# A change to a kernel

A Trainium2 kernel in Tile. Each change is traced through the code before it is run; then its result is given, and at the end why.

## The inputs

From the reference program:

~~~python
kernel_name = 'mk_metaformer_d4_conv_nhwc128_228c95'
~~~

The reference program's inputs, by name, type and shape:

~~~text
x: float32 [4, 64, 128, 128]
L0_conv_k_spec: float32 [1, 8, 16, 9, 2]
L0_conv_k_sw: float32 [1, 8]
L0_conv_k_sb: float32 [8]
L0_conv_q_spec: float32 [1, 8, 16, 9, 2]
L0_conv_q_sw: float32 [1, 8]
L0_conv_q_sb: float32 [8]
L0_conv_v_spec: float32 [1, 8, 16, 9, 2]
L0_conv_v_sw: float32 [1, 8]
L0_conv_v_sb: float32 [8]
L0_conv_p_spec: float32 [8, 1, 32, 17, 2]
L0_conv_p_sw: float32 [8, 1]
L0_conv_p_sb: float32 [1]
L0_conv_m1_spec: float32 [1, 1, 32, 17, 2]
L0_conv_m1_sw: float32 [1, 1]
L0_conv_m1_sb: float32 [1]
L0_conv_m2_spec: float32 [1, 1, 32, 17, 2]
L0_conv_m2_sw: float32 [1, 1]
L0_conv_m2_sb: float32 [1]
L0_conv_n1_g: float32 [1]
L0_conv_n1_b: float32 [1]
L0_conv_an_g: float32 [1]
L0_conv_an_b: float32 [1]
L0_conv_n2_g: float32 [1]
L0_conv_n2_b: float32 [1]
L0_conv_mo_g: float32 [1]
L0_conv_mo_b: float32 [1]
L0_ffn_W: float32 [128, 128]
L0_ffn_V: float32 [128, 128]
L0_ffn_gamma: float32 [128]
L0_ffn_beta: float32 [128]
L1_conv_enc_w: float32 [256, 128]
L1_conv_enc_b: float32 [256]
L1_conv_dec_w: float32 [128, 256]
L1_conv_dec_b: float32 [128]
L1_ffn_router_w: float32 [128, 8]
L1_ffn_router_b: float32 [8]
L1_ffn_expert_w: float32 [8, 128, 128]
L1_ffn_expert_b: float32 [8, 128]
L2_conv_ln_g: float32 [64]
L2_conv_ln_b: float32 [64]
L2_conv_in_proj_w: float32 [256, 64]
L2_conv_conv_w: float32 [128, 1, 4]
L2_conv_conv_b: float32 [128]
L2_conv_x_proj_w: float32 [36, 128]
L2_conv_dt_proj_w: float32 [128, 4]
L2_conv_dt_proj_b: float32 [128]
L2_conv_A_log: float32 [128, 16]
L2_conv_D: float32 [128]
L2_conv_out_proj_w: float32 [64, 128]
L2_conv_fc1_w: float32 [512, 128]
L2_conv_fc1_b: float32 [512]
L2_conv_fc2_w: float32 [128, 512]
L2_conv_fc2_b: float32 [128]
L2_ffn_W: float32 [128, 128]
L2_ffn_V: float32 [128, 128]
L2_ffn_gamma: float32 [128]
L2_ffn_beta: float32 [128]
L3_conv_gcn_weight: float32 [1024, 1024]
L3_conv_gcn_bias: float32 [1024]
L3_conv_gcn_q_w: float32 [256, 1024]
L3_conv_gcn_q_b: float32 [256]
L3_conv_gcn_k_w: float32 [256, 1024]
L3_conv_gcn_k_b: float32 [256]
L3_conv_gcn_v_w: float32 [1024, 1024]
L3_conv_gcn_v_b: float32 [1024]
L3_conv_q_w: float32 [256, 1024]
L3_conv_q_b: float32 [256]
L3_conv_k_w: float32 [256, 1024]
L3_conv_k_b: float32 [256]
L3_conv_v_w: float32 [1024, 1024]
L3_conv_v_b: float32 [1024]
L3_ffn_gate_w: float32 [64, 128]
L3_ffn_gate_b: float32 [64]
L3_ffn_weight1: float32 [64, 129, 512]
L3_ffn_weight2: float32 [64, 513, 128]
~~~

## The kernel

This version passes the check below. Parts that the changes do not touch are left out, as marked.

~~~python
import math
from contextlib import ExitStack
import numpy as np
import concourse.bass as bass
import concourse.tile as tile
from concourse import mybir
from concourse.masks import make_identity
F32 = mybir.dt.float32
I32 = mybir.dt.int32
# ... lines 10 to 15 stand in the diff
PSUM = bass.MemoryType.PSUM
DRAM = bass.MemoryType.DRAM
P = 128
B, H, W, C = 4, 64, 128, 128
NI = B * H
class Env:
    def __init__(self, ctx, tc):
        self.tc, self.nc = tc, tc.nc
        nc = self.nc
        pool = ctx.enter_context(tc.tile_pool(name="env", bufs=1))
        self.cells = pool
        self.scratch = ctx.enter_context(tc.tile_pool(name="scratch", bufs=4))
        self.ident = pool.tile([P, P], F32, name="ident")
        make_identity(nc, self.ident)
        self.mean_w = pool.tile([P, P], F32, name="mean_w")
        nc.vector.memset(self.mean_w, 1.0 / P)
        self.eps5 = pool.tile([P, 1], F32, name="eps5")
        nc.vector.memset(self.eps5, 1e-5)
        self.eps6 = pool.tile([P, 1], F32, name="eps6")
        nc.vector.memset(self.eps6, 1e-6)
def rsqrt(env, out, var, eps):
    nc = env.nc
    p, n = out.shape
    v = env.scratch.tile([P, 32], F32, name="rsqrt_v")[0:p, 0:n]
    t = env.scratch.tile([P, 32], F32, name="rsqrt_t")[0:p, 0:n]
    nc.vector.tensor_scalar(v, var, eps[0:p], None, ALU.add)
    nc.scalar.activation(out, v, AF.Sqrt)
    nc.vector.reciprocal(out, out)
# ... lines 44 to 47 left out
def row_stats(env, pool, x, n, tag):
    nc = env.nc
    st = pool.tile([P, n, 6], F32, name=tag + "_st")
    mv = pool.tile([P, n, 2], F32, name=tag + "_mv")
    for j in range(n):
        nc.vector.bn_stats(st[:, j, :], x[:, j, :])
        nc.vector.bn_aggr(mv[:, j, :], st[:, j, :])
    return mv
def layer_norm(env, pool, y, x, n, eps, tag):
    nc = env.nc
    mv = row_stats(env, pool, x, n, tag)
    rs = pool.tile([P, n], F32, name=tag + "_rs")
    rsqrt(env, rs, mv[:, :, 1], eps)
    for j in range(n):
        nc.vector.tensor_scalar(
            y[:, j, :], x[:, j, :], mv[:, j, 0:1], rs[:, j : j + 1], ALU.subtract, ALU.mult
        )
    return mv, rs
def image_stats(env, pool, psum, mv, n, tag):
    nc = env.nc
    mu = pool.tile([P, n], F32, name=tag + "_mu")
    var = pool.tile([P, n], F32, name=tag + "_var")
    d = pool.tile([P, n], F32, name=tag + "_d")
    ps = psum.tile([P, n], F32, name="stat")
    nc.tensor.matmul(ps, env.mean_w, mv[:, :, 0], start=True, stop=True)
    nc.vector.tensor_copy(mu, ps)
    nc.vector.tensor_sub(d, mv[:, :, 0], mu)
    nc.vector.tensor_mul(d, d, d)
    nc.vector.tensor_add(d, d, mv[:, :, 1])
    ps2 = psum.tile([P, n], F32, name="stat")
    nc.tensor.matmul(ps2, env.mean_w, d, start=True, stop=True)
    nc.vector.tensor_copy(var, ps2)
    return mu, var
def l0_constants():
# ... lines 82 to 85 left out
    th = 2 * np.pi * np.outer(n, kx) / 128
    fx = np.concatenate([np.cos(th), -np.sin(th)], 1) / 128
    k64 = np.arange(-32, 32)
    e = np.einsum("hk,wk->wh", np.exp(2j * np.pi * np.outer(np.arange(64), k64) / 64),
# ... lines 90 to 125 left out
def inverse_dft(nc, sb, psum, l1, l2, n, ex, ey, use):
    for t0 in range(0, n, 4):
        pz = psum.tile([34, 4, W], F32, name="pz")
# ... lines 129 to 133 left out
        pi = psum.tile([P, 4, C], F32, name="pi")
# ... lines 135 to 137 left out
def l0_conv(env, x, out, tscr, prm, cst):
    nc, tc = env.nc, env.tc
    KCH = ((0, 11), (11, 22), (22, 32))
    with ExitStack() as ctx:
        cp = ctx.enter_context(tc.tile_pool(name="l0cst", bufs=1))
# ... lines 143 to 166 left out
        low = [cp.tile([32, P, 34], F32, name="l1_%d" % g) for g in range(2)]
        mix = [cp.tile([P, P], F32, name="at2_%d" % g) for g in range(2)]
        with tc.tile_pool(name="l0modes", bufs=1) as mp:
# ... lines 170 to 181 left out
            with tc.tile_pool(name="l0w", bufs=1) as wp:
# ... lines 183 to 210 left out
                t0 = wp.tile([P, 1], F32, name="t0")
                nc.vector.tensor_copy(dc, sc["p_sb"])
                for h in range(8):
# ... lines 214 to 218 left out
                    pr, pi = p[:, :, :, 0], p[:, :, :, 1]
# ... lines 220 to 237 left out
            for g in range(2):
                i0 = g * P
                with ExitStack() as gctx:
# ... lines 241 to 245 left out
                    with tc.tile_pool(name="l0a", bufs=1) as ap, tc.tile_pool(name="l0b", bufs=2) as bp, tc.tile_pool(
# ... lines 247 to 252 left out
                            xt = bp.tile([P, NB, C], F32, name="xt")
# ... lines 254 to 271 left out
                                p1 = psum.tile([P, 192], F32, name="p1")
# ... lines 273 to 276 left out
                                p2 = psum.tile([64, 8, 64], F32, name="p2")
# ... lines 278 to 292 left out
                    with tc.tile_pool(name="l0a", bufs=1) as ap, tc.tile_pool(name="l0b", bufs=2) as bp, tc.tile_pool(
# ... lines 294 to 318 left out
                                pt = psum.tile([96, 3, P], F32, name="p1")
# ... lines 320 to 324 left out
                            psc = psum.tile([P, P], F32, name="p2")
# ... lines 326 to 350 left out
                            pt = psum.tile([P, P], F32, name="p1")
# ... lines 352 to 374 left out
                            pt = psum.tile([32, 4, P], F32, name="p1")
# ... lines 376 to 378 left out
                        pt = psum.tile([P, P], F32, name="p1")
# ... lines 380 to 382 left out
                        pt = psum.tile([P, P], F32, name="p1")
                        nc.tensor.transpose(pt, ah, env.ident)
                        nc.vector.scalar_tensor_tensor(at2, pt, acol, env.ident, ALU.mult, ALU.add)
        for g in range(2):
            i0 = g * P
            with tc.tile_pool(name="l0y", bufs=1) as yp:
                y = yp.tile([P, P, C], F32, name="y")
                with tc.tile_pool(name="l0t", bufs=1) as tp, tc.tile_pool(name="l0tp", bufs=3, space=PSUM) as psum:
# ... lines 391 to 394 left out
                        pm = psum.tile([P, 4, P], F32, name="pm")
# ... lines 396 to 400 left out
def l0_mixer(env, x, out, i0, y, l1, fx, fy, ex, ey, mw, sc):
    nc, tc = env.nc, env.tc
    NB = 16
    with tc.tile_pool(name="l0m", bufs=2) as sb, tc.tile_pool(name="l0s", bufs=2) as sm, tc.tile_pool(
# ... lines 405 to 409 left out
                p1 = psum.tile([P, 8, 64], F32, name="p1", bufs=1)
# ... lines 411 to 415 left out
                p2 = psum.tile([32, 8, 34], F32, name="p2", bufs=1)
# ... lines 417 to 449 left out
            xt = sb.tile([P, NB, C], F32, name="xt")
# ... lines 451 to 506 left out
def rnn_ffn(env, x, out, w, vt, gamma, beta):
    nc, tc = env.nc, env.tc
    T = H * W
    L, NCH = RNN_L, T // RNN_L
    with tc.tile_pool(name="rc", bufs=1) as cp, tc.tile_pool(name="rw", bufs=3) as sb:
        xn = cp.tile([P, B, T], F32, name="xn")
# ... lines 513 to 517 left out
        bt = cp.tile([P, 1], F32, name="bt")
# ... lines 519 to 521 left out
        st = cp.tile([P, NI // 4, 6], F32, name="st")
        bias = cp.tile([P, 1], F32, name="bias")
        start = cp.tile([P, B, NCH], F32, name="start")
        nc.vector.memset(start, 0.0)
        steps = xn.rearrange("p b (k l) -> p b k l", l=L)
        def inputs(psum, stats):
            for i in range(0, NI, 4):
                xt = sb.tile([P, 4, C], F32, name="xt")
                nc.sync.dma_start(xt, x[i : i + 4].rearrange("t w c -> w t c"))
                ln = sb.tile([P, 4, C], F32, name="ln")
# ... lines 532 to 542 left out
        def step(zp, t, prev, put):
            for b in range(0, B, 2):
                z = zp.tile([P, 2, NCH], F32, name="z")
                nc.tensor.matmul(z, wt, steps[:, b : b + 2, :, t], start=True, stop=prev is None)
                if prev is not None:
                    nc.tensor.matmul(z, vt_sb, prev(b), start=False, stop=True)
                put(z, b)
# ... lines 550 to 557 left out
        with tc.tile_pool(name="rp", bufs=2, space=PSUM) as psum:
# ... lines 559 to 562 left out
            mv = cp.tile([P, 2], F32, name="mv")
# ... lines 564 to 574 left out
        with tc.tile_pool(name="rz", bufs=4, space=PSUM) as zp:
# ... lines 576 to 578 left out
                def put(z, b):
                    if t < L - 1:
                        sigmoid(new[:, b : b + 2, :], z)
                    else:
                        sigmoid(start[:, b : b + 2, 1:NCH], z[:, :, 0 : NCH - 1])
# ... lines 584 to 605 left out
        xv = x.rearrange("(b h) w c -> h w b c", b=B)
        ov = out.rearrange("(b h) w c -> h w b c", b=B)
        with tc.tile_pool(name="rt", bufs=3, space=PSUM) as tp:
            for h in range(H):
                xt = sb.tile([P, B, C], F32, name="xt")
# ... lines 611 to 641 left out
def l1_sort(env, dscr, pk):
    nc, tc = env.nc, env.tc
    n = W * W
    with tc.tile_pool(name="sk", bufs=1) as kp, tc.tile_pool(name="st", bufs=3) as sb:
        for g in range(2):
            key = kp.tile([P, n], F32, name="key")
# ... lines 648 to 692 left out
NSORT = 8192
ROW0 = [n * (2 * W - 1 - n) // 2 for n in range(W)]
SEG, TIES = 256, 64
# ... lines 696 to 718 left out
def l1_ranks(env, dscr, pk, masks, tables):
# ... lines 720 to 723 left out
    with ExitStack() as ctx:
        kp = ctx.enter_context(tc.tile_pool(name="sk", bufs=1))
        mp = ctx.enter_context(tc.tile_pool(name="sm", bufs=3))
        sb = ctx.enter_context(tc.tile_pool(name="sb", bufs=2))
        psum = ctx.enter_context(tc.tile_pool(name="sp", bufs=1, space=PSUM))
# ... lines 729 to 742 left out
        first = kp.tile([P, 2], F32, name="first")
# ... lines 744 to 805 left out
            at = sb.tile([P, NSORT // SEG, 8], U32, name="at")
# ... lines 807 to 821 left out
            cp = sb.tile([P, NSORT // SEG, 8], I32, name="cp")
# ... lines 823 to 894 left out
        tiles = [[keys[0], keys[1]], [keys[2], keys[1]]]
# ... lines 896 to 908 left out
        pm = psum.tile([1, P], F32, name="pm")
# ... lines 910 to 921 left out
    yt = sb.tile([P, n, P], F32, name=tag + "T")
# ... lines 923 to 928 left out
def l1_distances(env, x, dscr):
    nc, tc = env.nc, env.tc
    with tc.tile_pool(name="dc", bufs=1) as cp, tc.tile_pool(name="ds", bufs=3) as sb, tc.tile_pool(
        name="dp", bufs=2, space=PSUM
    ) as psum:
# ... lines 934 to 936 left out
        for i in range(0, NI, 4):
            xt = sb.tile([P, 4, C], F32, name="xt")
            nc.sync.dma_start(xt, x[i : i + 4].rearrange("t w c -> w t c"))
            _, xT = normed_transposed(env, sb, psum, xt, 4, env.eps6, "xl")
# ... lines 941 to 947 left out
            pr = psum.tile([P, 4, P], F32, name="pr")
# ... lines 949 to 954 left out
def l1_layer(env, x, out, dscr, pk, masks, cv, ff, tables):
# ... lines 956 to 958 left out
    NB, E = 8, 8
    with tc.tile_pool(name="ec", bufs=1) as cp, tc.tile_pool(name="es", bufs=2) as sb, tc.tile_pool(
        name="ep", bufs=1, space=PSUM
    ) as psum, tc.tile_pool(name="ep2", bufs=2, space=PSUM) as ps2:
# ... lines 963 to 970 left out
        pm = psum.tile([P, C], F32, name="pl")
# ... lines 972 to 977 left out
        pm = psum.tile([P, C], F32, name="pl")
# ... lines 979 to 996 left out
        for i in range(0, NI, NB):
            xt = sb.tile([P, NB, C], F32, name="xt")
# ... lines 999 to 1001 left out
            half = rt.rearrange("p t m -> p (t m)").bitcast(I16).rearrange("p (t m s) -> p t m s", t=NB, s=2)
            above = sb.tile([P, NB, W], F32, name="above")
# ... lines 1004 to 1006 left out
            _, xT = normed_transposed(env, sb, ps2, xt, NB, env.eps6, "xl")
            nc.vector.tensor_add(xt, xt, cst.unsqueeze(1).to_broadcast([P, NB, C]))
            for j0 in range(0, NB, 4):
                pt = ps2.tile([P, 4, P], F32, name="pt")
                for j in range(4):
                    nc.tensor.matmul(pt[:, j, :], env.ident, below_t[:, j0 + j, :], start=True, stop=False)
                    nc.tensor.matmul(pt[:, j, :], above[:, j0 + j, :], env.ident, start=False, stop=True)
                wT = sb.tile([P, 4, P], F32, name="wT")
                nc.scalar.activation(wT, pt, AF.Ln, scale=1.0 / (W * W))
# ... lines 1016 to 1019 left out
                nc.vector.reciprocal(ws, pw)
# ... lines 1021 to 1024 left out
                nc.scalar.copy(v, pv)
                po = ps2.tile([P, 4, C], F32, name="pv")
                for j in range(4):
                    nc.tensor.matmul(po[:, j, :], wT[:, j, :], v[:, j, :], start=True, stop=True)
                for j in range(4):
                    xj = xt[:, j0 + j, :]
                    nc.vector.scalar_tensor_tensor(xj, po[:, j, :], ws[:, j : j + 1], xj, ALU.mult, ALU.add)
            _, xT = normed_transposed(env, sb, ps2, xt, NB, env.eps5, "xl")
# ... lines 1033 to 1036 left out
            nc.vector.tensor_add(e, pl, rb.unsqueeze(1).to_broadcast([P, NB, E]))
            mx = sb.tile([P, NB], F32, name="mx")
            nc.vector.tensor_reduce(mx, e, AX.X, ALU.max)
            nc.vector.tensor_sub(e, e, mx.unsqueeze(2).to_broadcast([P, NB, E]))
            nc.scalar.activation(e, e, AF.Exp)
            sm = sb.tile([P, NB], F32, name="sm")
            nc.vector.tensor_reduce(sm, e, AX.X, ALU.add)
            nc.vector.reciprocal(sm, sm)
            nc.vector.tensor_mul(e, e, sm.unsqueeze(2).to_broadcast([P, NB, E]))
            ei = e.unsqueeze(3).to_broadcast([P, NB, E, E])
            ej = e.unsqueeze(2).to_broadcast([P, NB, E, E])
# ... lines 1048 to 1051 left out
            nc.vector.tensor_mul(eq, eq, below.unsqueeze(1).to_broadcast([P, NB, E, E]))
# ... lines 1053 to 1056 left out
            nc.vector.scalar_tensor_tensor(g, rk, 1.5, e, ALU.is_lt, ALU.mult)
            nc.vector.tensor_reduce(sm, g, AX.X, ALU.add)
            nc.vector.reciprocal(sm, sm)
            nc.vector.tensor_mul(g, g, sm.unsqueeze(2).to_broadcast([P, NB, E]))
            for j0 in range(0, NB, 4):
                pg = psum.tile([E, 4, P], F32, name="pl")
                for j in range(4):
                    nc.tensor.transpose(pg[:, j, :], g[:, j0 + j, :], env.ident)
                gT = sb.tile([E, 4, P], F32, name="gT")
                nc.scalar.copy(gT, pg)
                pb = psum.tile([P, 4, C], F32, name="pb")
                for j in range(4):
                    nc.tensor.matmul(pb[:, j, :], gT[:, j, :], eb8, start=True, stop=True)
                nc.vector.tensor_add(xt[:, j0 : j0 + 4, :], xt[:, j0 : j0 + 4, :], pb)
                for j in range(j0, j0 + 4):
                    xj = xt[:, j, :]
                    for k in range(0, E, 4):
                        pe = ps2.tile([P, 4, C], F32, name="pv")
                        nc.tensor.matmul(pe, xT[:, j, :], ew[:, k : k + 4, :], start=True, stop=True)
                        for q in range(4):
                            nc.vector.scalar_tensor_tensor(
                                xj, pe[:, q, :], g[:, j, k + q : k + q + 1], xj, ALU.mult, ALU.add
                            )
            nc.gpsimd.dma_start(out[i : i + NB].rearrange("t w c -> w t c"), xt)
# ... lines 1081 to 1093 stand in the diff
            nc.sync.dma_start(t, src)
            return t
        half = cp.tile([P, P], F32, name="half")
        nc.vector.memset(half, 0.0)
        for b in range(2):
            nc.vector.memset(half[b * H : b * H + H, b * H : b * H + H], 1.0 / H)
        win = cp.tile([P, 2 * D], F32, name="win")
        lg = cp.tile([P, 1], F32, name="lg")
        lb = cp.tile([P, 1], F32, name="lb")
        for b in range(2):
            s = slice(b * H, b * H + H)
# ... lines 1105 to 1121 stand in the diff
        nc.scalar.activation(am, am, AF.Exp)
        nc.vector.tensor_scalar(am, am, -1.0, None, ALU.mult)
        dd = load("dd", [P, 1], prm["D"].unsqueeze(1))
        wo = load("wo", [P, H], prm["out_proj_wT"])
        f1 = load("f1", [P, F, P], prm["fc1_wT"].rearrange("c (k f) -> c k f", k=F))
# ... lines 1127 to 1248 stand in the diff
    nc.vector.tensor_reduce(m, e, AX.X, ALU.max)
    nc.vector.tensor_scalar(e, e, m, None, ALU.subtract)
    nc.scalar.activation(e, e, AF.Exp)
    nc.vector.tensor_reduce(m, e, AX.X, ALU.add)
    nc.vector.reciprocal(m, m)
    nc.vector.tensor_scalar(e, e, m, None, ALU.mult)
def l3_conv(env, x, out, prm):
    nc, tc = env.nc, env.tc
    PIX, G, KT, O = 1024, 32, 8, 2
    TOP = 2 * G // 3
    with ExitStack() as ctx:
        cp = ctx.enter_context(tc.tile_pool(name="gc", bufs=1))
        xl = [cp.tile([P, W, C], F32, name="xl%d" % g) for g in range(2)]
        gb = [cp.tile([P, P], F32, name="gb%d" % g) for g in range(2)]
        with ExitStack() as mctx:
            mp = mctx.enter_context(tc.tile_pool(name="gm", bufs=1))
            sb = mctx.enter_context(tc.tile_pool(name="gs", bufs=2))
            psum = mctx.enter_context(tc.tile_pool(name="gp", bufs=2, space=PSUM))
            poolT = mp.tile([P, KT, 2 * P], F32, name="poolT")
            for g in range(2):
                pooled = mp.tile([P, PIX], F32, name="pooled")
                for w0 in range(0, W, 4):
                    xw = xl[g][:, w0 : w0 + 4, :]
                    nc.sync.dma_start(xw, x[g * P : g * P + P, w0 : w0 + 4, :])
                    layer_norm(env, sb, xw, xw, 4, env.eps6, "ln")
                    nc.vector.tensor_reduce(
                        pooled[:, w0 * 8 : w0 * 8 + 32], xw.rearrange("p a (q b) -> p q a b", b=4), AX.XY, ALU.add
                    )
                nc.vector.tensor_scalar(pooled, pooled, 1.0 / 16, None, ALU.mult)
                for k in range(0, KT, 4):
                    pt = psum.tile([P, 4, P], F32, name="pa")
                    for j in range(4):
                        nc.tensor.transpose(pt[:, j, :], pooled[:, (k + j) * P : (k + j + 1) * P], env.ident)
                    nc.scalar.copy(poolT[:, k : k + 4, g * P : g * P + P], pt)
            preT = mp.tile([P, KT, P], F32, name="preT")
# ... lines 1284 to 1286 left out
            def column(name, n):
                t = mp.tile([P, n], F32, name=name)
                nc.sync.dma_start(t, prm[name].rearrange("(k p) -> p k", p=P))
                return t
            def weights(name, o0):
                wt = sb.tile([P, KT, O * P], F32, name="w256")
                nc.sync.dma_start(wt, prm[name].rearrange("(k p) o -> p k o", p=P)[:, :, o0 : o0 + O * P])
                return wt
            def project(name, src, n):
                wt = weights(name + "_wT", 0)
                bias = column(name + "_b", O)
                dst = mp.tile([P, O, n], F32, name=name)
                for o in range(O):
                    ps = psum.tile([P, n], F32, name="pa")
                    for k in range(KT):
                        nc.tensor.matmul(
                            ps, wt[:, k, o * P : o * P + P], src[:, k, :], start=(k == 0), stop=(k == KT - 1)
                        )
                    nc.scalar.activation(dst[:, o, :], ps, AF.Identity, bias=bias[:, o : o + 1])
                return dst
            row = mp.tile([P, PIX], F32, name="row")
            q = project("gcn_q", preT, P)
            k_ = project("gcn_k", preT, P)
            pa = psum.tile([P, P], F32, name="pa")
            for o in range(O):
                nc.tensor.matmul(pa, k_[:, o, :], q[:, o, :], start=(o == 0), stop=(o == O - 1))
            adj = mp.tile([P, G], F32, name="adj")
            for b in range(B):
                s = slice(b * G, b * G + G)
                nc.vector.tensor_copy(adj[s], pa[s, s])
            softmax_rows(env, mp, adj, G, "adj_m")
            below = mp.tile([P, PIX], F32, name="pooled").rearrange("p (i j) -> p i j", i=G)
# ... lines 1319 to 1321 left out
            ai = adj.unsqueeze(2).to_broadcast([P, G, G])
# ... lines 1323 to 1344 left out
            pa = psum.tile([P, P], F32, name="pa")
# ... lines 1346 to 1348 left out
            bias = column("gcn_v_b", KT)
            vT = mp.tile([P, KT, P], F32, name="vT")
            for p in range(KT):
                if p % O == 0:
                    wt = weights("gcn_v_wT", p * P)
                ps = psum.tile([P, P], F32, name="pa")
# ... lines 1355 to 1359 left out
            def wide(src, wname):
                for h in range(0, PIX, O * P):
                    wt = weights(wname, h)
                    ps = psum.tile([P, O * P], F32, name="pw")
# ... lines 1364 to 1369 left out
            bias = column("gcn_bias", KT)
            posT = mp.tile([P, KT, P], F32, name="vT")
            for k in range(KT):
                ps = psum.tile([P, P], F32, name="pa")
# ... lines 1374 to 1376 left out
            key = project("k", poolT, 2 * P)
# ... lines 1378 to 1383 left out
            for g in range(2):
                pa = psum.tile([P, P], F32, name="pa")
# ... lines 1386 to 1398 left out
                pa = psum.tile([P, P], F32, name="pa")
# ... lines 1400 to 1402 left out
                for h in range(2):
                    ps = psum.tile([P, 512], F32, name="pw")
# ... lines 1405 to 1410 left out
                pa = psum.tile([P, P], F32, name="pa")
# ... lines 1412 to 1415 left out
        with tc.tile_pool(name="go", bufs=3) as sb, tc.tile_pool(name="gop", bufs=4, space=PSUM) as psum:
            for g in range(2):
                for w0 in range(0, W, 8):
                    xt = sb.tile([P, 8, C], F32, name="xt")
                    nc.sync.dma_start(xt, x[g * P : g * P + P, w0 : w0 + 8, :])
                    for w in range(0, 8, 4):
                        ps = psum.tile([P, 4, C], F32, name="ps")
# ... lines 1423 to 1425 left out
def l3_ffn(env, x, out, prm):
    nc, tc = env.nc, env.tc
    E, K, T, KH = 64, 8, H * W, 4
    rows = x.rearrange("t w c -> (t w) c")
    with ExitStack() as ctx:
        cp = ctx.enter_context(tc.tile_pool(name="xc", bufs=1))
        sb = ctx.enter_context(tc.tile_pool(name="xs", bufs=2))
# ... lines 1433 to 1438 left out
        b1 = cp.tile([P, E, KH], F32, name="b1")
        b2 = cp.tile([P, C], F32, name="b2")
        for b in range(2):
            nc.sync.dma_start(b2[b * E : b * E + E], prm["weight2"][:, KH * P, :])
        with tc.tile_pool(name="xp", bufs=2, space=PSUM) as psum, tc.tile_pool(name="xq", bufs=1) as qp:
# ... lines 1444 to 1446 left out
                pt = psum.tile([P, E], F32, name="ps")
                nc.tensor.transpose(pt, b1r[:, k, :], env.ident[0:E, 0:E])
                nc.vector.tensor_copy(b1[:, :, k], pt)
            for g in range(2):
                lg = prob[g]
                for b in range(2):
                    for h in range(0, H, 4):
                        i = (2 * g + b) * H + h
                        xt = sb.tile([P, 4, C], F32, name="xt")
                        nc.sync.dma_start(xt, x[i : i + 4].rearrange("t w c -> w t c"))
                        _, xT = normed_transposed(env, sb, psum, xt, 4, env.eps5, "xl")
                        ps = psum.tile([E, 4 * P], F32, name="ps")
# ... lines 1459 to 1473 left out
                rest = qp.tile([P, T], F32, name="rest")
                nc.vector.match_replace(rest, top, lg, -1.0)
                nc.vector.scalar_tensor_tensor(lg, rest, 0.0, lg, ALU.is_lt, ALU.mult)
                at = sb.tile([P, K], I32, name="at")
# ... lines 1478 to 1481 left out
                xg = sb.tile([P, K, C], F32, name="xg")
# ... lines 1483 to 1492 left out
                pt = psum.tile([P, P], F32, name="ps")
# ... lines 1494 to 1496 left out
        NE = 4
        with tc.tile_pool(name="xw", bufs=3) as wp, tc.tile_pool(name="xwp", bufs=2, space=PSUM) as psum:
            for e0 in range(0, E, NE):
                w1 = wp.tile([P, NE, KH * P], F32, name="w1")
# ... lines 1501 to 1517 left out
                po = psum.tile([P, NE, B], F32, name="po")
# ... lines 1519 to 1524 left out
        with tc.tile_pool(name="xo", bufs=3) as op, tc.tile_pool(name="xop", bufs=3, space=PSUM) as psum:
# ... lines 1526 to 1537 left out
                            ps = psum.tile([P, 4, C], F32, name="ps")
# ... lines 1539 to 1545 left out
def metaformer(tc, a, out, cst):
    with ExitStack() as ctx:
        env = Env(ctx, tc)
        nc = tc.nc
        dp = ctx.enter_context(tc.tile_pool(name="dram", bufs=1, space=DRAM))
        state = [dp.tile([NI, W, C], F32, name="state%d" % i) for i in range(6)]
# ... lines 1552 to 1563 left out
        f0, f2 = part("L0_ffn_"), part("L2_ffn_")
# ... lines 1565 to 1596 left out
~~~

## The check

Each version is built for the chip and then run in the instruction-level simulator with its race detector on. The run must end, and the outputs must be finite and agree with the reference within bounds. A version can fail by a data race, a semaphore race, a deadlock, NaN or inf, wrong values, a read of memory that it has not written, or a refusal by the build. The simulator fills memory that was never written with NaN and refuses most reads of bytes that still belong to an earlier tile. Tile gives a tile its slot at its first write; tiles of one tag take their slots in the order in which the code first writes them, while other ready work may be reordered; a deadlock over slots is found when the kernel is built.

## Change 1, to the kernel above

~~~diff
--- before.py
+++ after.py
@@ -10,6 +10,7 @@
 U32 = mybir.dt.uint32
 I16 = mybir.dt.int16
 U8 = mybir.dt.uint8
+BF16 = mybir.dt.bfloat16
 AF = mybir.ActivationFunctionType
 ALU = mybir.AluOpType
 AX = mybir.AxisListType
@@ -1081,13 +1082,16 @@
 def l2_conv(env, x, out, prm):
     nc, tc = env.nc, env.tc
     D, S, R, F = 128, 16, 4, 4
-    NW = 4
+    NW, N = 4, 2 * S
     L = NW * C
+    HG = 4
+    LAG = 4
+    T = 2 * S
     with ExitStack() as ctx:
         cp = ctx.enter_context(tc.tile_pool(name="mc", bufs=1))
         sb = ctx.enter_context(tc.tile_pool(name="ms", bufs=2))
-        psum = ctx.enter_context(tc.tile_pool(name="mp", bufs=2, space=PSUM))
-        pbc = ctx.enter_context(tc.tile_pool(name="mb", bufs=3, space=PSUM))
+        pa = ctx.enter_context(tc.tile_pool(name="mp", bufs=2, space=PSUM))
+        pB = ctx.enter_context(tc.tile_pool(name="mb", bufs=2, space=PSUM))
         p1 = ctx.enter_context(tc.tile_pool(name="m1", bufs=1, space=PSUM))
         def load(name, shape, src):
             t = cp.tile(shape, F32, name=name)
@@ -1105,17 +1109,35 @@
             nc.sync.dma_start(win[s], prm["in_proj_wT"])
             nc.sync.dma_start(lg[s], prm["ln_g"].unsqueeze(1))
             nc.sync.dma_start(lb[s], prm["ln_b"].unsqueeze(1))
-        pb = psum.tile([P, 2], F32, name="pa")
+        pb = pa.tile([P, 2], F32, name="pa")
         for k in range(2):
             nc.tensor.matmul(pb[:, k : k + 1], win[0:H, k * D : k * D + D], lb[0:H], start=True, stop=True)
         bin_ = cp.tile([P, 2], F32, name="bin")
         nc.vector.tensor_copy(bin_, pb)
-        nc.vector.tensor_scalar(win, win, lg, None, ALU.mult)
+        nc.vector.tensor_scalar(win, win, lg, -1.0, ALU.mult, ALU.mult)
         cw = load("cw", [P, 4], prm["conv_w"].rearrange("d o k -> d (o k)"))
         cb = load("cb", [P, 1], prm["conv_b"].unsqueeze(1))
-        xp = load("xp", [P, R + 2 * S], prm["x_proj_wT"])
-        xr = cp.tile([P, 2 * S, P], F32, name="xr")
-        nc.vector.tensor_copy(xr, xp[:, R:].unsqueeze(2).to_broadcast([P, 2 * S, P]))
+        cwb = cp.tile([P, 4, P], F32, name="cwb")
+        nc.vector.tensor_copy(cwb, cw.unsqueeze(2).to_broadcast([P, 4, P]))
+        wconv = cp.tile([P, 4, D], F32, name="wconv")
+        for k in range(4):
+            pc = pa.tile([P, D], F32, name="pa")
+            nc.tensor.matmul(pc, cwb[:, k, :], env.ident, start=True, stop=True)
+            nc.vector.tensor_mul(wconv[:, k, :], win[:, 0:D], pc)
+        csum = cp.tile([P, 4], F32, name="csum")
+        nc.vector.tensor_copy(csum[:, 0:1], cw[:, 0:1])
+        for k in range(1, 4):
+            nc.vector.tensor_add(csum[:, k : k + 1], csum[:, k - 1 : k], cw[:, k : k + 1])
+        nc.vector.tensor_scalar(csum, csum, bin_[:, 0:1], None, ALU.mult)
+        nc.vector.tensor_add(cb, cb, csum[:, 3:4])
+        xp = cp.tile([P, 3 * N + R], F32, name="xp")
+        for k in range(3):
+            nc.sync.dma_start(xp[:, k * N : k * N + N], prm["x_proj_wT"][:, R:])
+        nc.sync.dma_start(xp[:, 3 * N :], prm["x_proj_wT"][:, 0:R])
+        pick = cp.tile([3 * N, N, P], BF16, name="pick")
+        for k in range(3):
+            q = slice(k * N, k * N + N)
+            nc.vector.tensor_copy(pick[q], env.ident[q, q].unsqueeze(2).to_broadcast([N, N, P]))
         dtw = load("dtw", [R, D], prm["dt_proj_wT"])
         dtb = load("dtb", [P, 1], prm["dt_proj_b"].unsqueeze(1))
         am = load("am", [P, S], prm["A_log"])
@@ -1127,122 +1149,293 @@
         b1 = load("b1", [P, F], prm["fc1_b"].rearrange("(k f) -> f k", k=F))
         f2 = load("f2", [P, F, C], prm["fc2_wT"].rearrange("(k f) c -> f k c", k=F))
         b2 = load("b2", [P, C], prm["fc2_b"].partition_broadcast(P))
+        minus1 = cp.tile([P, 1], F32, name="minus1")
+        nc.vector.memset(minus1, -1.0)
         state = [cp.tile([P, S], F32, name="state%d" % b) for b in range(2)]
-        for g in range(2):
+        chunks = [(g, w0) for g in range(2) for w0 in range(0, W, NW)]
+        boxes = [{} for _ in chunks]
+        turns = {}
+        def at(turn, *steps):
+            turns.setdefault(turn, []).extend(steps)
+        def base_table():
+            nc.scalar.preload_act_table_set("natural_log_exp_and_others")
+        def tile_of(box, key, shape, name=None, bufs=2, dt=F32, pool=None):
+            box[key] = (pool or sb).tile(shape, dt, name=name or key, bufs=bufs)
+            return box[key]
+        def norm(n, t0):
+            g, w0 = chunks[n]
+            x_ = boxes[n]
             xg = x[g * P : g * P + P]
-            last = [None, None]
-            for w0 in range(0, W, NW):
-                xt = sb.tile([P, NW, C], F32, name="xt")
-                nc.sync.dma_start(xt, xg[:, w0 : w0 + NW, :])
-                xc = sb.tile([P, NW, C], F32, name="xc")
-                layer_norm(env, sb, xc, xt, NW, env.eps6, "ln")
-                xn = xc.rearrange("p w c -> p (w c)")
-                pm = psum.tile([P, L], F32, name="pa")
-                nc.tensor.matmul(pm, half, xn, start=True, stop=True)
-                nc.vector.tensor_sub(xn, xn, pm)
-                sq = sb.tile([P, L], F32, name="sq")
-                nc.scalar.activation(sq, xn, AF.Square)
-                pm = psum.tile([P, L], F32, name="pa")
-                nc.tensor.matmul(pm, half, sq, start=True, stop=True)
-                v = sb.tile([P, L], F32, name="v")
-                nc.vector.tensor_scalar(v, pm, env.eps5, None, ALU.add)
-                nc.scalar.activation(sq, v, AF.Sqrt)
-                nc.vector.reciprocal(sq, sq)
-                t = sb.tile([P, L], F32, name="t")
-                nc.vector.tensor_mul(t, sq, sq)
-                nc.vector.tensor_mul(t, t, v)
-                nc.vector.tensor_scalar(t, t, -0.5, 1.5, ALU.mult, ALU.add)
-                nc.vector.tensor_mul(xn, xn, sq)
-                nc.vector.tensor_mul(xn, xn, t)
+            def start():
+                nc.sync.dma_start(tile_of(x_, "xt", [P, NW, C]), xg[:, w0 : w0 + NW, :])
+                tile_of(x_, "st", [P, NW, 6])
+                tile_of(x_, "mv", [P, NW, 2])
+            def stats(js):
+                for j in js:
+                    nc.vector.bn_stats(x_["st"][:, j, :], x_["xt"][:, j, :])
+                    nc.vector.bn_aggr(x_["mv"][:, j, :], x_["st"][:, j, :])
+            def var():
+                nc.vector.tensor_scalar(tile_of(x_, "v4", [P, NW]), x_["mv"][:, :, 1], env.eps6, None, ALU.add)
+            def root():
+                rs = tile_of(x_, "rs4", [P, NW])
+                nc.scalar.activation(rs, x_["v4"], AF.Ln)
+                nc.scalar.activation(rs, rs, AF.Exp, scale=-0.5)
+            def scale(js):
+                rs = x_["rs4"]
+                if 0 in js:
+                    t4, v4 = tile_of(x_, "t4", [P, NW]), x_["v4"]
+                    nc.vector.scalar_tensor_tensor(t4, rs, -0.5, rs, ALU.mult, ALU.mult)
+                    nc.vector.tensor_mul(t4, t4, v4)
+                    nc.vector.scalar_tensor_tensor(rs, t4, 1.5, rs, ALU.add, ALU.mult)
+                    tile_of(x_, "xn", [P, 3 + L], bufs=3)
+                for j in js:
+                    nc.vector.tensor_scalar(
+                        x_["xn"][:, 3 + j * C : 3 + j * C + C], x_["xt"][:, j, :], x_["mv"][:, j, 0:1],
+                        rs[:, j : j + 1], ALU.subtract, ALU.mult,
+                    )
+            def mean():
+                nc.tensor.matmul(tile_of(x_, "pm", [P, L], "pn", 1, pool=p1), half, x_["xn"][:, 3:], start=True, stop=True)
+            def centre():
+                nc.vector.tensor_sub(x_["xn"][:, 3:], x_["xn"][:, 3:], x_["pm"])
+            def square():
+                nc.scalar.activation(tile_of(x_, "sq", [P, L], bufs=1), x_["xn"][:, 3:], AF.Square)
+            def mean2():
+                nc.tensor.matmul(tile_of(x_, "pm", [P, L], "pn", 1, pool=p1), half, x_["sq"], start=True, stop=True)
+            def log():
+                nc.scalar.activation(tile_of(x_, "v", [P, L], bufs=1), x_["pm"], AF.Identity, bias=env.eps5)
+                nc.scalar.activation(tile_of(x_, "rs", [P, L], bufs=1), x_["v"], AF.Ln)
+            def exp():
+                nc.scalar.activation(x_["rs"], x_["rs"], AF.Exp, scale=-0.5)
+                nc.scalar.activation(tile_of(x_, "r2", [P, L], bufs=1), x_["rs"], AF.Square, scale=math.sqrt(0.5))
+            def newton1():
+                nc.gpsimd.tensor_tensor(x_["r2"], x_["r2"], x_["v"], ALU.mult)
+            def newton2():
+                nc.vector.scalar_tensor_tensor(x_["rs"], x_["r2"], -1.5, x_["rs"], ALU.add, ALU.mult)
+            def done():
+                xn = x_["xn"]
+                if w0 == 0:
+                    nc.gpsimd.memset(xn[:, 0:3], 0.0)
+                else:
+                    nc.gpsimd.tensor_copy(xn[:, 0:3], boxes[n - 1]["xn"][:, L : L + 3])
+                nc.gpsimd.tensor_tensor(xn[:, 3:], xn[:, 3:], x_["rs"], ALU.mult)
+            at(t0, start)
+            at(t0 + 14, lambda: stats((0, 1)))
+            at(t0 + 15, lambda: stats((2, 3)), var)
+            at(t0 + 17, root)
+            at(t0 + 18, lambda: scale((0, 1)))
+            at(t0 + 19, lambda: scale((2, 3)))
+            at(t0 + 20, mean)
+            at(t0 + 21, centre)
+            at(t0 + 22, square)
+            at(t0 + 23, mean2)
+            at(t0 + 24, log)
+            at(t0 + 25, exp)
+            at(t0 + 26, newton1)
+            at(t0 + 28, newton2)
+            at(t0 + 29, done)
+        def project(n, t0):
+            g, w0 = chunks[n]
+            x_ = boxes[n]
+            def load_res():
+                xg = x[g * P : g * P + P]
+                for b in range(2):
+                    res = tile_of(x_, "res%d" % b, [P, NW // 2, C], bufs=3)
+                    xv = xg[b * H : b * H + H].rearrange("h (q s) c -> s h q c", s=2)
+                    for s in range(2):
+                        nc.sync.dma_start(res[s * H : s * H + H], xv[s, :, w0 // 2 : w0 // 2 + NW // 2, :])
+            def conv(b):
+                hs = slice(b * H, b * H + H)
+                pc = tile_of(x_, "pc%d" % b, [P, L], "pa", pool=pa)
+                for k in range(4):
+                    nc.tensor.matmul(pc, wconv[hs, k, :], x_["xn"][hs, k : k + L], start=(k == 0), stop=(k == 3))
+                if w0 == 0:
+                    for t in range(3):
+                        nc.vector.tensor_sub(pc[:, t : t + 1], pc[:, t : t + 1], csum[:, 2 - t : 3 - t])
+            def silu():
+                for b in range(2):
+                    nc.scalar.activation(tile_of(x_, "xs%d" % b, [P, L]), x_["pc%d" % b], AF.Silu, bias=cb)
                 for b in range(2):
                     hs = slice(b * H, b * H + H)
-                    xv = xg[hs].rearrange("h (q s) c -> s h q c", s=2)
-                    ov = out[g * P + b * H : g * P + b * H + H].rearrange("h (q s) c -> s h q c", s=2)
-                    qs = slice(w0 // 2, w0 // 2 + NW // 2)
-                    res = sb.tile([P, NW // 2, C], F32, name="res")
-                    for s in range(2):
-                        nc.sync.dma_start(res[s * H : s * H + H], xv[s, :, qs, :])
-                    xi = sb.tile([P, 3 + L], F32, name="xi%d" % b)
-                    if w0 == 0:
-                        nc.vector.memset(xi[:, 0:3], 0.0)
-                    else:
-                        nc.vector.tensor_copy(xi[:, 0:3], last[b][:, L : L + 3])
-                    last[b] = xi
-                    pi = psum.tile([P, L], F32, name="pa")
-                    nc.tensor.matmul(pi, win[hs, 0:D], xn[hs], start=True, stop=True)
-                    nc.scalar.activation(xi[:, 3:], pi, AF.Identity, bias=bin_[:, 0:1])
-                    pz = psum.tile([P, L], F32, name="pa")
-                    nc.tensor.matmul(pz, win[hs, D:], xn[hs], start=True, stop=True)
-                    z = sb.tile([P, L], F32, name="z")
-                    nc.scalar.activation(z, pz, AF.Silu, bias=bin_[:, 1:2])
-                    xs = sb.tile([P, L], F32, name="xs")
-                    nc.vector.tensor_scalar(xs, xi[:, 0:L], cw[:, 0:1], None, ALU.mult)
-                    for k in range(1, 4):
-                        nc.vector.scalar_tensor_tensor(xs, xi[:, k : k + L], cw[:, k : k + 1], xs, ALU.mult, ALU.add)
-                    nc.scalar.activation(xs, xs, AF.Silu, bias=cb)
-                    pr = psum.tile([R, L], F32, name="pa")
-                    nc.tensor.matmul(pr, xp[:, 0:R], xs, start=True, stop=True)
-                    r = sb.tile([R, L], F32, name="r")
-                    nc.scalar.copy(r, pr)
-                    pu = psum.tile([P, L], F32, name="pa")
-                    nc.tensor.matmul(pu, dtw, r, start=True, stop=True)
-                    u = sb.tile([P, L], F32, name="u")
-                    nc.scalar.activation(u, pu, AF.Identity, bias=dtb)
-                    e = sb.tile([P, L], F32, name="e")
-                    nc.scalar.activation(e, u, AF.Abs)
-                    nc.scalar.activation(e, e, AF.Exp, scale=-1.0)
-                    w = sb.tile([P, L], F32, name="w")
-                    nc.vector.tensor_scalar(w, e, 1.0, None, ALU.add)
-                    lw = sb.tile([P, L], F32, name="lw")
-                    nc.scalar.activation(lw, w, AF.Ln)
-                    nc.vector.tensor_scalar(w, w, -1.0, 1e-30, ALU.add, ALU.add)
-                    nc.vector.reciprocal(w, w)
-                    nc.vector.scalar_tensor_tensor(lw, lw, 1e-30, w, ALU.add, ALU.mult)
-                    nc.vector.tensor_mul(lw, lw, e)
-                    dt = sb.tile([P, L], F32, name="dt")
-                    nc.vector.scalar_tensor_tensor(dt, u, 0.0, lw, ALU.max, ALU.add)
-                    dx = sb.tile([P, L], F32, name="dx")
-                    nc.vector.tensor_mul(dx, dt, xs)
-                    hist = sb.tile([P, S, L], F32, name="hist")
-                    py = p1.tile([P, L], F32, name="py")
-                    for s in range(S):
-                        da = sb.tile([P, L], F32, name="da", bufs=3)
-                        nc.scalar.activation(da, dt, AF.Exp, scale=am[:, s : s + 1])
-                        pB = pbc.tile([P, L], F32, name="pbc")
-                        nc.tensor.matmul(pB, xr[:, s, :], xs, start=True, stop=True)
-                        db = sb.tile([P, L], F32, name="db", bufs=3)
-                        nc.vector.tensor_mul(db, dx, pB)
-                        first = 0.0 if w0 == 0 else state[b][:, s : s + 1]
-                        nc.vector.tensor_tensor_scan(hist[:, s, :], da, db, first, ALU.mult, ALU.add)
-                        pC = pbc.tile([P, L], F32, name="pbc")
-                        nc.tensor.matmul(pC, xr[:, S + s, :], xs, start=True, stop=True)
-                        nc.vector.tensor_mul(db, hist[:, s, :], pC)
-                        nc.tensor.matmul(py, env.ident, db, start=(s == 0), stop=(s == S - 1))
-                    nc.vector.tensor_copy(state[b], hist[:, :, L - 1])
-                    y = sb.tile([P, L], F32, name="y")
-                    nc.vector.scalar_tensor_tensor(y, xs, dd, py, ALU.mult, ALU.add)
-                    nc.vector.tensor_mul(y, y, z)
-                    po = psum.tile([P, NW, H], F32, name="pa")
-                    for j in range(NW):
-                        nc.tensor.matmul(po[:, j, :], y[:, j * C : j * C + C], wo, start=True, stop=True)
-                    o = sb.tile([P, NW * H], F32, name="o")
-                    nc.scalar.copy(o, po.rearrange("c w h -> c (w h)"))
-                    pf = p1.tile([P, F, NW * H], F32, name="pf")
+                    pz = tile_of(x_, "pz%d" % b, [P, L], "pa", pool=pa)
+                    nc.tensor.matmul(pz, win[hs, D:], x_["xn"][hs, 3:], start=True, stop=True)
+                for b in range(2):
+                    nc.scalar.activation(
+                        tile_of(x_, "z%d" % b, [P, L]), x_["pz%d" % b], AF.Silu, bias=bin_[:, 1:2]
+                    )
+                base_table()
+            def bcr(b):
+                ps = tile_of(x_, "ps%d" % b, [3 * N + R, L], "pa", pool=pa)
+                nc.tensor.matmul(ps, xp, x_["xs%d" % b], start=True, stop=True)
+                nc.scalar.copy(tile_of(x_, "bt%d" % b, [3 * N, L], dt=BF16), ps[0 : 3 * N])
+                nc.scalar.copy(tile_of(x_, "r%d" % b, [R, L], bufs=1), ps[3 * N :])
+            def rest(b):
+                nc.vector.tensor_sub(
+                    tile_of(x_, "rest%d" % b, [2 * N, L], bufs=1), x_["ps%d" % b][0 : 2 * N], x_["bt%d" % b][0 : 2 * N]
+                )
+            def middle(b):
+                nc.scalar.copy(x_["bt%d" % b][0 : 2 * N], x_["rest%d" % b])
+            def low(b):
+                bt = x_["bt%d" % b]
+                nc.gpsimd.tensor_tensor(bt[0:N], x_["rest%d" % b][0:N], bt[0:N], ALU.subtract)
+            def steps(b):
+                pu = tile_of(x_, "pu%d" % b, [P, L], "pa", pool=pa)
+                nc.tensor.matmul(pu, dtw, x_["r%d" % b], start=True, stop=True)
+            def parts(b):
+                pu = x_["pu%d" % b]
+                nc.scalar.activation(tile_of(x_, "e%d" % b, [P, L], bufs=1), pu, AF.Abs, bias=dtb)
+                nc.scalar.activation(tile_of(x_, "up%d" % b, [P, L], bufs=1), pu, AF.Relu, bias=dtb)
+            def exp(b):
+                nc.scalar.activation(x_["e%d" % b], x_["e%d" % b], AF.Exp, scale=-1.0)
+            def one_more(b):
+                w = tile_of(x_, "w%d" % b, [P, L], bufs=1)
+                nc.scalar.activation(w, x_["e%d" % b], AF.Identity, bias=1.0)
+                nc.scalar.activation(tile_of(x_, "w1%d" % b, [P, L], "w1", 1), w, AF.Identity, bias=minus1)
+            def log(b):
+                nc.scalar.activation(x_["w%d" % b], x_["w%d" % b], AF.Ln)
+            def lost(b):
+                nc.gpsimd.tensor_tensor(x_["e%d" % b], x_["e%d" % b], x_["w1%d" % b], ALU.subtract)
+            def add_lost(b):
+                nc.gpsimd.tensor_tensor(x_["up%d" % b], x_["up%d" % b], x_["e%d" % b], ALU.add)
+            def size(b):
+                nc.gpsimd.tensor_tensor(
+                    tile_of(x_, "dt%d" % b, [P, L]), x_["w%d" % b], x_["up%d" % b], ALU.add
+                )
+            def scaled(b):
+                nc.gpsimd.tensor_tensor(
+                    tile_of(x_, "dx%d" % b, [P, L]), x_["dt%d" % b], x_["xs%d" % b], ALU.mult
+                )
+            at(t0, lambda: conv(0))
+            at(t0 + 1, lambda: conv(1))
+            at(t0 + 2, silu)
+            at(t0 + 4, lambda: bcr(0))
+            at(t0 + 5, lambda: bcr(1), lambda: rest(0))
+            at(t0 + 6, lambda: middle(0), lambda: rest(1))
+            at(t0 + 7, lambda: middle(1))
+            at(t0 + 9, lambda: low(0))
+            at(t0 + 10, lambda: low(1))
+            at(t0 + 11, lambda: steps(0))
+            at(t0 + 12, lambda: parts(0), lambda: steps(1))
+            at(t0 + 13, lambda: exp(0), lambda: parts(1))
+            at(t0 + 14, lambda: one_more(0), lambda: exp(1))
+            at(t0 + 15, lambda: lost(0))
+            at(t0 + 16, lambda: one_more(1), lambda: log(0))
+            at(t0 + 17, lambda: lost(1), lambda: log(1))
+            at(t0 + 18, lambda: add_lost(0))
+            at(t0 + 19, lambda: size(0))
+            at(t0 + 20, lambda: add_lost(1), load_res)
+            at(t0 + 21, lambda: size(1))
+            at(t0 + 22, lambda: scaled(0))
+            at(t0 + 24, lambda: scaled(1))
+        def leave(n, t0):
+            g, w0 = chunks[n]
+            x_ = boxes[n]
+            def sums(b):
+                y = tile_of(x_, "y%d" % b, [P, L], bufs=1)
+                nc.vector.scalar_tensor_tensor(y, x_["xs%d" % b], dd, x_["py%d" % b], ALU.mult, ALU.add)
+            def gate(b):
+                nc.gpsimd.tensor_tensor(x_["y%d" % b], x_["y%d" % b], x_["z%d" % b], ALU.mult)
+            def project_out(b):
+                po = p1.tile([P, NW, H], F32, name="pn")
+                for j in range(NW):
+                    nc.tensor.matmul(po[:, j, :], x_["y%d" % b][:, j * C : j * C + C], wo, start=True, stop=True)
+                nc.scalar.copy(tile_of(x_, "o%d" % b, [P, NW * H], bufs=1), po.rearrange("c w h -> c (w h)"))
+            def bias(b):
+                res = x_["res%d" % b]
+                nc.gpsimd.tensor_tensor(res, res, b2.unsqueeze(1).to_broadcast([P, NW // 2, C]), ALU.add)
+            def layer1(b):
+                for k0 in range(0, F, 2):
+                    pf = tile_of(x_, "pf%d%d" % (b, k0), [P, 2, NW * H], "pa", pool=pa)
+                    for k in range(2):
+                        nc.tensor.matmul(pf[:, k, :], f1[:, k0 + k, :], x_["o%d" % b], start=True, stop=True)
+            def gelu(b):
+                gl = tile_of(x_, "gl%d" % b, [P, F, NW * H], bufs=1)
+                for k in range(F):
+                    nc.scalar.activation(
+                        gl[:, k, :], x_["pf%d%d" % (b, k // 2 * 2)][:, k % 2, :], AF.Gelu, bias=b1[:, k : k + 1]
+                    )
+            def layer2(b):
+                p2 = tile_of(x_, "p2%d" % b, [P, NW // 2, C], "pn", 1, pool=p1)
+                for q in range(NW // 2):
                     for k in range(F):
-                        nc.tensor.matmul(pf[:, k, :], f1[:, k, :], o, start=True, stop=True)
-                    gl = sb.tile([P, F, NW * H], F32, name="gl")
-                    for k in range(F):
-                        nc.scalar.activation(gl[:, k, :], pf[:, k, :], AF.Gelu, bias=b1[:, k : k + 1])
-                    p2 = psum.tile([P, NW // 2, C], F32, name="pa")
-                    for q in range(NW // 2):
-                        for k in range(F):
-                            nc.tensor.matmul(
-                                p2[:, q, :], gl[:, k, q * P : q * P + P], f2[:, k, :], start=(k == 0), stop=(k == F - 1)
-                            )
-                    nc.vector.tensor_add(res, res, b2.unsqueeze(1).to_broadcast([P, NW // 2, C]))
-                    nc.vector.tensor_add(res, res, p2)
-                    for s in range(2):
-                        nc.gpsimd.dma_start(ov[s, :, qs, :], res[s * H : s * H + H])
+                        nc.tensor.matmul(
+                            p2[:, q, :], x_["gl%d" % b][:, k, q * P : q * P + P], f2[:, k, :],
+                            start=(k == 0), stop=(k == F - 1),
+                        )
+            def put(b):
+                res = x_["res%d" % b]
+                nc.vector.tensor_add(res, res, x_["p2%d" % b])
+                ov = out[g * P + b * H : g * P + b * H + H].rearrange("h (q s) c -> s h q c", s=2)
+                for s in range(2):
+                    nc.sync.dma_start(ov[s, :, w0 // 2 : w0 // 2 + NW // 2, :], res[s * H : s * H + H])
+            at(t0 - S + LAG, lambda: sums(0))
+            at(t0 - S + LAG + 3, lambda: gate(0))
+            at(t0 + LAG, lambda: sums(1))
+            at(t0 + LAG + 1, lambda: gate(1))
+            at(t0 + 6, lambda: project_out(0))
+            at(t0 + 7, lambda: project_out(1), lambda: bias(0))
+            at(t0 + 8, lambda: layer1(0), lambda: bias(1))
+            at(t0 + 9, lambda: gelu(0), lambda: layer1(1), lambda: gelu(1), base_table)
+            at(t0 + 11, lambda: layer2(0))
+            at(t0 + 12, lambda: put(0), lambda: layer2(1))
+            at(t0 + 13, lambda: put(1))
+        def unit(t):
+            n, b, s = t // T, t % T // S, t % S
+            return boxes[n], b, s, chunks[n][1] == 0
+        units = len(chunks) * T
+        live = {}
+        def decay(t):
+            x_, b, s, _ = unit(t)
+            da = sb.tile([P, L], F32, name="da", bufs=5)
+            nc.scalar.activation(da, x_["dt%d" % b], AF.Exp, scale=am[:, s : s + 1])
+            live["da", t] = da
+        def spread(t):
+            x_, b, s, _ = unit(t)
+            bs = pB.tile([P, L], F32, name="bs")
+            nc.tensor.matmul(bs, pick[:, s, :], x_["bt%d" % b], start=True, stop=True)
+            cs = p1.tile([P, L], F32, name="cs")
+            nc.tensor.matmul(cs, pick[:, S + s, :], x_["bt%d" % b], start=True, stop=True)
+            cc = sb.tile([P, L], F32, name="cc", bufs=4)
+            nc.scalar.copy(cc, cs)
+            live["bs", t], live["cc", t] = bs, cc
+        def one_state(t):
+            x_, b, s, first = unit(t)
+            db = p1.tile([P, L], F32, name="db")
+            nc.vector.tensor_mul(db, x_["dx%d" % b], live.pop(("bs", t)))
+            if s % HG == 0:
+                live["hist"] = sb.tile([P, HG, L], F32, name="hist", bufs=3)
+            hist = live["hist"]
+            h = hist[:, s % HG, :]
+            nc.vector.tensor_tensor_scan(
+                h, live.pop(("da", t)), db, 0.0 if first else state[b][:, s : s + 1], ALU.mult, ALU.add
+            )
+            gs = sb.tile([P, L], F32, name="gs", bufs=6)
+            nc.gpsimd.tensor_tensor(gs, h, live.pop(("cc", t)), ALU.mult)
+            if s % HG == HG - 1:
+                nc.gpsimd.tensor_copy(state[b][:, s - HG + 1 : s + 1], hist[:, :, L - 1])
+            live["gs", t] = gs
+        def summed(t):
+            x_, b, s, _ = unit(t)
+            if s == 0:
+                tile_of(x_, "py%d" % b, [P, L], "py", 1, pool=p1)
+            nc.tensor.matmul(x_["py%d" % b], env.ident, live.pop(("gs", t)), start=(s == 0), stop=(s == S - 1))
+        nc.scalar.activation(minus1, minus1, AF.Copy)
+        with tc.manual_schedule():
+            base_table()
+            for n in range(len(chunks)):
+                norm(n, T * (n - 2))
+                project(n, T * (n - 1))
+                leave(n, T * (n + 1))
+            for t in range(-2 * T, units + T):
+                if 0 <= t + 3 < units:
+                    decay(t + 3)
+                if 0 <= t + 1 < units:
+                    spread(t + 1)
+                if 0 <= t < units:
+                    one_state(t)
+                if 0 <= t - LAG + 1 < units:
+                    summed(t - LAG + 1)
+                for step in turns.pop(t, ()):
+                    step()
 def softmax_rows(env, sb, e, n, name):
     nc = env.nc
     m = sb.tile([P, 1], F32, name=name)
~~~

### Trace

1. Hunks in order.
 - BF16 is added.
 - `l2_conv` pools: `pa` (tag `pa`, 2 bufs), `pB` (tag `bs`, 2), `p1` (tags `pn`, `cs`, `db`, `py`, 1 each).
 - Setup: `win` negated; `wconv`, `csum`, `cb`, the 100-column `xp` and bf16 `pick` built.
 - The chunk loop becomes 64 chunks whose steps are placed at turns (`T` = 32, `LAG` = 4) by `norm`, `project`, `leave`, `decay`, `spread`, `one_state` and `summed`.
 - All turns are issued inside `tc.manual_schedule()`.

2. PSUM capacity. `pa` takes 2 banks, `bs` 2, and `pn`, `cs`, `db`, `py` one each: 8 of 8. Every tile is at most 512 fp32 per partition (`[P, L]` is 512, `[P, 2, NW * H]` is 2*256, `[P, NW, H]` is 256). It fits exactly.

3. Algebra. Is the sign consistent? `win` is scaled by `lg` and -1. `newton2` forms `(r2 - 1.5) * rs`, which is negative, so `done` leaves a negated `xn` and the two signs cancel. In `wconv`, `cwb[:, k, :].T @ ident` gives `cw[d, k]` along columns, as needed. At `w0 == 0`, column t lacks taps 0 to 2-t, and `csum[:, 2 - t : 3 - t]` is that prefix sum times the input bias. `pb` reads `win` before it is scaled. These close.

4. bf16 split. `bt` rows 64:96 keep the high part, rows 32:64 take bf16 of `rest`, and rows 0:32 take `rest - bt`. `pick` sums the three rows over K = 96. Start partitions 0, 32, 64 and 96 are used.

5. Operand legality. `tensor_mul(db, dx, bs)` and the scan with `db` each have one PSUM input, within the limit in the Trainium skill's PSUM page. The Pool operands (among them `rest`, `bt`, `r2`, `hist`, `cc`, `gs`, `y`, `res`) are all in SBUF. Nothing is refused here.

6. Tag `pa`, turn modulo 32. `conv` writes at 0 and 1; `silu` at 2 reads `pc0` and `pc1`, then writes `pz0` and `pz1`. `bcr` runs at 4 and 5, with reads at 5 and 6. `layer1(0)` at 8 is read by `gelu(0)` at 9 before `layer1(1)`. `steps` runs at 11 and 12, each `pu` read one turn later and before its slot is needed. Two slots suffice, with this exact chain: `pz0` takes the slot of `pc0`, and `pz1` takes that of `pc1`, so `pz1` must wait for the Silu that reads `pc1`.

7. Tag `pn`. Turns 6, 7, 11 to 12, 12 to 13, 20 to 21 and 23 to 24. At turn 12, `put(0)` is listed before `layer2(1)`. No overlap.

8. Tag `py`, one slot. `summed(t - LAG + 1)` issues unit t-3. For chunk 0, unit 15 is issued at turn 18 and unit 16, the first write of `py1`, at turn 19. The read of `py0` is `at(t0 - S + LAG, lambda: sums(0))`, with t0 = 32: turn 20. The new tile's first write therefore stands in the code before the old tile's last read. Is it a cycle? PE stops at unit 16 until DVE reaches `sums(0)`. DVE must first run `one_state(20)`, whose `bs` comes from `spread(20)`, issued in turn 19 before `summed`. So with order held only within each engine DVE can get there, and the wait resolves. With order held across engines it cannot.

9. Tags of the unit loop. `da` is written three turns ahead (4 live of 5), `bs` one ahead (2 of 2), `cc` has 2 of 4, `gs` has 4 of 6, and `hist` rotates over 3. None of these blocks.

10. Longer-lived tags, two slots each. `bt1` of chunk 0 is last read by `spread(31)` at turn 30, and chunk 2 writes it at turn 37. `dt` and `dx` of chunk 2 are written from turn 51, after chunk 0's last reads. `xn` has three slots; for chunk 3 it is written at turn 50, after chunk 0's last read. `res` has three. These close.

11. Tag `xs1`, two slots. Chunk n writes it in `silu` at turn 32(n-1)+2: chunk 0 at -30, chunk 1 at 2, chunk 2 at 34. Chunk 2 takes chunk 0's slot. The last read of chunk 0's `xs1` is `sums(1)`, from `at(t0 + LAG, lambda: sums(1))` with t0 = 32: turn 36. The overwrite is placed two turns before the read, so the ACT Silu for `xs1` at turn 34 must wait for the DVE instruction of turn 36.

12. Does that wait resolve, as in step 8?
 - ACT is held at the `xs1` Silu of turn 34.
 - PE's step at turn 34 issues `pz0`, then `pz1`. By step 6, `pz1` needs the slot of `pc1`, whose reader is that same held Silu, so PE stops there.
 - PE's next work is turn 35: `spread(36)`, which writes `bs` for unit 36.
 - DVE at turn 36 runs `one_state(36)` before the turn's steps. `nc.vector.tensor_mul(db, x_["dx%d" % b], live.pop(("bs", t)))` needs that `bs`, so DVE stops and never reaches `sums(1)`.
 
 The circle is ACT `xs1` → DVE `sums(1)` → DVE `one_state(36)` → PE `spread(36)` → PE `pz1` → ACT `xs1`. It needs only the issued order within each engine, so a schedule held across engines is stuck as well.

13. Could another slot break the circle? `tile_of(x_, "xs%d" % b, [P, L])` uses the default `bufs=2`, and chunk 1's `xs1` is still to be used by units 48 to 63 in `sums(1)` at turn 68. Neither slot is free at turn 34. `z1` shows the same inversion: written at turn 34 for chunk 2, while chunk 0's copy is read by `gate(1)` at turn 37. Only moving `sums(1)` ahead of the blocked work would open the circle, and the block is under `tc.manual_schedule()`. That call's implementation is not in the printed code; its name and the hand-numbered turns indicate that issued order is kept.

14. Weighing. The arithmetic, PSUM capacity and operands close. The `py` inversion of step 8 comes first in the code and is fatal only if order is held across engines. The `xs1` circle of steps 11 and 12 is met under either reading of the fixed order, and a slot deadlock is found when the kernel is built, before any value is computed. The forecast is a deadlock over tile slots; the remaining doubt is whether the scheduler may move the DVE read forward.

Verdict before the run: it deadlocks (chance of passing: 10 in 100).

### Result

The version deadlocked.

~~~text
DeadlockException: Deadlock detected!
Tile xt_59308 (needed by I-59309, InstDMACopy from kernel.py::1170) is waiting for a slot of tag 'xt' (without tag= or offset=, a tile's tag is its name) of pool 'ms' (bufs=2); all of that tag's slots are held by xt_58554, xt_58712.
Tile w1_58630 (needed by I-58631, InstActivation from kernel.py::1292) is waiting for a slot of tag 'w1' (without tag= or offset=, a tile's tag is its name) of pool 'ms' (bufs=1); all of that tag's slots are held by w1_58628.
If the tiles on a line above must be live at the same time, raise bufs= for their tag or give some of them another tag.
  line 1786, in kernel: with tile.TileContext(nc) as tc:
~~~

## Trying a fix

`w1_58630` waits for tag `w1` of pool `ms`, whose one slot `w1_58628` holds. For b = 1, `one_more` names `tile_of(x_, "w%d" % b, [P, L], bufs=1)` as `w1`, and its second line names the difference `"w1"` too. The second Activation reads the first tile, which `log(1)` and `size(1)` still need, so its output never gets the slot. ACT stops there; `xt_59308`, queued behind `xt_58554` and `xt_58712`, is likely only a consequence. The added literal `"w1"` set this off, so the difference needs its own tag. That the `xt` loads ran ahead suggests that order is kept per engine, under which the `xs1` circle of steps 11 and 12 and the `z1` inversion of step 13 would follow. A third slot for each is needed; moving `sums(1)` would disturb the turns.

~~~diff
--- before.py
+++ after.py
@@ -1254,5 +1254,5 @@
             def silu():
                 for b in range(2):
-                    nc.scalar.activation(tile_of(x_, "xs%d" % b, [P, L]), x_["pc%d" % b], AF.Silu, bias=cb)
+                    nc.scalar.activation(tile_of(x_, "xs%d" % b, [P, L], bufs=3), x_["pc%d" % b], AF.Silu, bias=cb)
                 for b in range(2):
                     hs = slice(b * H, b * H + H)
@@ -1261,5 +1261,5 @@
                 for b in range(2):
                     nc.scalar.activation(
-                        tile_of(x_, "z%d" % b, [P, L]), x_["pz%d" % b], AF.Silu, bias=bin_[:, 1:2]
+                        tile_of(x_, "z%d" % b, [P, L], bufs=3), x_["pz%d" % b], AF.Silu, bias=bin_[:, 1:2]
                     )
                 base_table()
@@ -1290,5 +1290,5 @@
                 w = tile_of(x_, "w%d" % b, [P, L], bufs=1)
                 nc.scalar.activation(w, x_["e%d" % b], AF.Identity, bias=1.0)
-                nc.scalar.activation(tile_of(x_, "w1%d" % b, [P, L], "w1", 1), w, AF.Identity, bias=minus1)
+                nc.scalar.activation(tile_of(x_, "w1%d" % b, [P, L], "wm", 1), w, AF.Identity, bias=minus1)
             def log(b):
                 nc.scalar.activation(x_["w%d" % b], x_["w%d" % b], AF.Ln)
~~~

Tag `wm` is shared only by the two differences, and `lost(0)` at turn 15 frees it before `one_more(1)` at turn 16. With three slots, chunk 2 writes `xs1` and `z1` without chunk 0's slots, which are free well before chunk 3 at turn 66. The patch adds five tiles of 2 KiB, to about 185 KB per partition by count, inside the 208 KiB. The remaining risk is a race or an inaccurate value that the deadlock hid. Chance of passing: 77 in 100.

The patched version passed the check.

The run confirms that the patch cures the fault for the check; the patched version was not run on a chip. The price is five more 2 KiB tiles, and no turn moved. The `xs` and `z` hunks were not tested apart from the rename, so neither is proven. "A third slot for each is needed" is too strong: by the printed turns, placing `sums(1)` and then `gate(1)` at turn 35 would also serve.

## Why change 1 failed

A tile without `tag=` or `offset=` takes its name as its tag, and `tile_of` passes `name or key`, so a formatted key and a literal can meet in one tag. With one slot, an instruction cannot read one tile of that tag and write another. Before the change the lines were protected: `w` had a tag of its own, and the subtraction of 1 was made in place on it.

On a chip. The build stops while the instructions are being ordered, so no program exists and nothing reaches a chip.

The trace in hindsight. Right outcome, wrong cause: the trace blamed the `xs1` circle at turn 34, but the build was stuck on tag `w1`, whose instruction stands at turn -16. Steps 11 and 12 decided it; the name collision was printed, yet no step formed the names of `one_more`.

In step 13, "Only moving `sums(1)` ahead of the blocked work would open the circle" is false: a third slot for `xs1` also opens it, since chunk 2 then does not wait for chunk 0's slot. The same step has units 48 to 63 use chunk 1's `xs1`; they read its `dt1`, `dx1` and `bt1`, and the read of `xs1` still to come is that of `sums(1)` at turn 68. In step 14, "The `xs1` circle of steps 11 and 12 is met" is false of this run, which stopped earlier.

The patched version keeps the `py` inversion and passes, so the inversion is no deadlock there, as the reading of step 8 with order held only within each engine predicts. The `xs1` doubt stays open: `xs` and `z` got their third slot in the same try, and no run had the rename without it. Steps 12 and 13 rested on the unprinted `tc.manual_schedule()`.

To carry over. When tile names are built by formatting an index into a prefix, write out every name for every index and look for two that coincide in one pool, above all with `bufs=1` and one tile read to make the other.
